# A change to a kernel

A Trainium2 kernel in raw Bass. Each change is traced through the code before it is run; then its result is given, and at the end why.

## The inputs

From the reference program:

~~~python
kernel_name = 'mk_vit_tower_postln_d2_tok_img768_r4_0d3096'
~~~

The reference program's inputs, by name, type and shape:

~~~text
x: float32 [64, 96, 96, 3]
L0_tok_W_proj: float32 [768, 192]
L0_tok_b_proj: float32 [192]
L0_tok_pos_table: float32 [36, 192]
L0_attn_W_Q: float32 [12, 192, 64]
L0_attn_b_Q: float32 [12, 64]
L0_attn_W_K: float32 [12, 192, 64]
L0_attn_b_K: float32 [12, 64]
L0_attn_W_V: float32 [12, 192, 64]
L0_attn_b_V: float32 [12, 64]
L0_attn_W_O: float32 [12, 64, 192]
L0_attn_b_O: float32 [192]
L0_ffn_gumbel_weights: float32 [3]
L0_ffn_n1l_g: float32 [192]
L0_ffn_n1l_b: float32 [192]
L0_ffn_n1s_g: float32 [192]
L0_ffn_n1s_b: float32 [192]
L0_ffn_w_qkv: float32 [192, 576]
L0_ffn_w_proj: float32 [192, 192]
L0_ffn_b_proj: float32 [192]
L0_ffn_n2l_g: float32 [192]
L0_ffn_n2l_b: float32 [192]
L0_ffn_n2s_g: float32 [192]
L0_ffn_n2s_b: float32 [192]
L0_ffn_w_fc1: float32 [192, 768]
L0_ffn_b_fc1: float32 [768]
L0_ffn_w_fc2: float32 [768, 192]
L0_ffn_b_fc2: float32 [192]
L1_attn_w_qkv: float32 [576, 192]
L1_attn_b_qkv: float32 [576]
L1_attn_w_proj: float32 [192, 192]
L1_attn_b_proj: float32 [192]
L1_ffn_router_w: float32 [192, 8]
L1_ffn_w_gate: float32 [8, 192, 192]
L1_ffn_w_up: float32 [8, 192, 192]
L1_ffn_w_down: float32 [8, 192, 192]
L1_ffn_ws_gate: float32 [192, 768]
L1_ffn_ws_up: float32 [192, 768]
L1_ffn_ws_down: float32 [768, 192]
L1_ffn_sg_w: float32 [192, 1]
L1_ffn_sg_b: float32 [1]
~~~

## The kernel

This version passes the check below. Parts that the changes do not touch are left out, as marked.

~~~python
from contextlib import ExitStack
import numpy as np
import concourse.bass as bass
import concourse.mybir as mybir
F32 = mybir.dt.float32
F32R = mybir.dt.float32r
U32 = mybir.dt.uint32
ALU = mybir.AluOpType
ACT = mybir.ActivationFunctionType
AX = mybir.AxisListType
P = 128
IMAGES, SIDE, PATCH = 64, 96, 16
SEQ = (SIDE // PATCH) ** 2
TOK = IMAGES * SEQ
D = 192
DB = D - P
PATCH_K = PATCH * PATCH * 3
HEADS = 12
HID = 768
# ... lines 20 to 25 left out
TILE = 96
TILES = 3
WIDE = UNITS * UNIT
HB = HEADS // 2
MT = 128
MW = 3 * MT
BANK = 512
STAGED = 3
POS_TILES = 9
NT = TOK // P
RING = 9
# ... lines 37 to 39 left out
class Split:
    def __init__(self, sb, name, n):
        self.n = n
        self.a_hi = sb(name + "_a_hi", [P, n], F32R)
        self.a_lo = sb(name + "_a_lo", [P, n], F32R)
        self.b_hi = sb(name + "_b_hi", [P, n], F32R)
        self.b_lo = sb(name + "_b_lo", [P, n], F32R)
class SplitX:
    def __init__(self, sb, name, n):
        self.a_hi = sb(name + "_a_hi", [P, n], F32R)
        self.a_lo = sb(name + "_a_lo", [P, n], F32R)
        self.b = sb(name + "_b", [P, n], F32R)
class GroupedWeights:
    def __init__(self, sb, name, n):
        self.n = n
        self.first_hi, self.first_lo = sb(name + "_first_hi", [P, n], F32R), sb(name + "_first_lo", [P, n], F32R)
        self.mid = sb(name + "_mid", [TILE, n], F32R)
        self.last_hi, self.last_lo = sb(name + "_last_hi", [TILE, n], F32R), sb(name + "_last_lo", [TILE, n], F32R)
class GroupedX:
    def __init__(self, sb, name, n):
        self.first, self.mid = sb(name + "_first", [P, n], F32R), sb(name + "_mid", [TILE, n], F32R)
        self.last_hi, self.last_lo = sb(name + "_last_hi", [TILE, n], F32R), sb(name + "_last_lo", [TILE, n], F32R)
# ... lines 62 to 64 left out
    for n, (weights, toks) in enumerate(pairs):
        last = nc.tensor.matmul(out, weights[:, cols], toks[:, :], start=(group == 0 and n == 0),
                                stop=(group == 2 and n == 2), skip_group_check=True)
# ... lines 68 to 87 left out
class Sems:
    def __init__(self, nc, prefix, kept):
        self._nc, self._prefix, self._made, self._kept = nc, prefix, {}, kept
# ... lines 91 to 94 left out
    def __getitem__(self, name):
        if name not in self._made:
            self._made[name] = self._nc.alloc_semaphore(name=f"{self._prefix}_{name}")
        return self._made[name]
def run_stages(nc, ctx, stages):
    block = ctx.enter_context(nc.Block())
    def emit(eng, programs):
        parts = [program(eng) for program in programs]
# ... lines 103 to 108 left out
    def _(sp):
        emit(sp, [stage[0] for stage in stages])
    @block.gpsimd
    def _(pool):
        emit(pool, [stage[1] for stage in stages])
    @block.tensor
    def _(pe):
        emit(pe, [stage[2] for stage in stages])
    @block.scalar
    def _(act):
        emit(act, [stage[3] for stage in stages])
    @block.vector
    def _(dve):
        emit(dve, [stage[4] for stage in stages])
def release(nc, kept):
# ... lines 124 to 131 stand in the diff
            self.x_a, self.x_b = self.turned_a, self.turned_b
            return
        def part(at, n):
            return room[:, at:at + n]
        self.x_hat = part(0, 3 * D).rearrange("p (t n) -> p t n", t=3)
        self.x_a, self.x_b = part(3 * D, MW), part(3 * D + MW, MW)[0:DB]
        at = 3 * D + 2 * MW
        self.stats = part(at, 18).rearrange("p (t n) -> p t n", t=3)
        self.mean_var = part(at + 18, 6).rearrange("p (t n) -> p t n", t=3)
        self.var, self.rstd = part(at + 24, 3), part(at + 27, 3)
    ROOM = 3 * D + 2 * MW + 30
    def statistics(self, dve, S):
        if self.norm is None:
            return
        dve.wait_ge(S[self.ready[0]], self.ready[1])
# ... lines 147 to 168 left out
    def turn(self, pe, S):
        if self.norm is None:
            pe.wait_ge(S[self.ready[0]], self.ready[1])
# ... lines 172 to 181 left out
    def round(self, act, S):
        nc = self.nc
        act.wait_ge(S["next_turned"], 1)
        if self.norm is not None:
            ga, gb, ba, bb = self.norm
            nc.scalar.activation(self.x_a, self.turned_a, ACT.Identity, bias=ba, scale=ga
                                 ).then_inc(S["next_affine"], 1)
            nc.scalar.activation(self.x_b, self.turned_b, ACT.Identity, bias=bb, scale=gb
                                 ).then_inc(S["next_affine"], 1)
# ... lines 191 to 198 stand in the diff
class FirstGroupedTokens(FirstTokens):
    ROOM = 3 * D + 2 * MW + 30
    def __init__(self, nc, psum, ident, neg_half, rows_, x, banks, ready, norm, room):
        self.nc, self.ident, self.neg_half, self.rows, self.ready, self.norm = nc, ident, neg_half, rows_, ready, norm
        self.x = x
        self.turned_a, self.turned_b = (psum[0:TILE, b * BANK:b * BANK + MW] for b in banks)
        self.x_hat = room[:, 0:3 * D].rearrange("p (t n) -> p t n", t=3)
        self.x_a, self.x_b = room[0:TILE, 3 * D:3 * D + MW], room[0:TILE, 3 * D + MW:3 * D + 2 * MW]
        at = 3 * D + 2 * MW
        self.stats = room[:, at:at + 18].rearrange("p (t n) -> p t n", t=3)
        self.mean_var = room[:, at + 18:at + 24].rearrange("p (t n) -> p t n", t=3)
        self.var, self.rstd = room[:, at + 24:at + 27], room[:, at + 27:at + 30]
# ... lines 211 to 217 left out
    def scale(self, act, S):
# ... lines 219 to 221 left out
        nc.scalar.activation(self.x_a, self.turned_a, ACT.Identity, bias=ba, scale=ga).then_inc(S["next_affine"], 1)
        nc.scalar.activation(self.x_b, self.turned_b, ACT.Identity, bias=bb, scale=gb).then_inc(S["next_affine"], 1)
    def round(self, act, S):
        nc, x = self.nc, self.x
        act.wait_ge(S["next_affine"], 2)
        nc.scalar.activation(x.first[0:DB, :], self.x_a[0:DB], ACT.Copy).then_inc(S["next_rounded"], 1)
        nc.scalar.activation(x.mid[DB:TILE, :], self.x_a[DB:TILE], ACT.Copy).then_inc(S["next_rounded"], 1)
        nc.scalar.activation(x.last_hi[:, :], self.x_b, ACT.Copy).then_inc(S["next_rounded"], 1)
        nc.scalar.activation(x.mid[0:32, :], self.x_a[DB:TILE], ACT.Copy).then_inc(S["next_rounded"], 1)
    def split(self, dve, S):
        x = self.x
        dve.wait_ge(S["next_rounded"], 3)
        self.nc.vector.tensor_tensor(x.first[DB:P, :], self.x_a[0:DB], x.first[0:DB, :].bitcast(F32), ALU.subtract)
        self.nc.vector.tensor_tensor(x.mid[32:DB, :], self.x_a[DB:TILE], x.mid[DB:TILE, :].bitcast(F32), ALU.subtract)
        self.nc.vector.tensor_tensor(x.last_lo[:, :], self.x_b, x.last_hi[:, :].bitcast(F32), ALU.subtract
                                     ).then_inc(S["next_split"], 1)
# ... lines 238 to 244 stand in the diff
    v_ring, vt_ring, z_ring = 5, 3, 3 * P
    def tiles_upto(g):
        return -(-WIDE * (g + 1) // P)
# ... lines 248 to 261 left out
    with Sems(nc, name, kept) as S, ExitStack() as ctx:
        def sb(nm, shape, dt=F32):
            return ctx.enter_context(nc.sbuf_tensor(f"{name}_{nm}", shape, dt))
        a_hi, a_lo, b_x = rings.a_hi, rings.a_lo, rings.b
# ... lines 266 to 278 left out
        def bank(b):
            return psum[:, b * BANK:(b + 1) * BANK]
# ... lines 281 to 284 left out
        def q_bank(c):
            return bank(0 if c % 2 == 0 else 6)[:, 0:WIDE]
        def k_bank(c):
            return bank(1 if c % 2 == 0 else 7)[:, 0:WIDE]
# ... lines 289 to 293 left out
        def group_cols(g):
            at = (g * WIDE) % (RING * P)
            return slice(at, at + WIDE)
        following = make_following(q[0][:, :, :].rearrange("p c n -> p (c n)"))
        last = per_group * (groups - 1)
        block = ctx.enter_context(nc.Block())
        @block.sync
        def _(sp):
# ... lines 302 to 310 left out
        def _(pool):
# ... lines 312 to 337 left out
            for p in range(2):
                nc.gpsimd.memset(k_diag[p][:, :, :, :].rearrange("p c a n -> p (c a n)"), 0.0
                                 ).then_inc(S["keys_cleared"], 1)
                nc.gpsimd.memset(q[p][:, :, WIDE:], 0.0).then_inc(S["pads_cleared"], 1)
# ... lines 342 to 357 left out
        def _(pe):
            def transpose_x(g):
                if g > 0:
                    pe.wait_ge(S["v_copied"], 2 * tiles_upto(g - 1))
                for n, t in enumerate(new_tiles(g)):
# ... lines 363 to 388 stand in the diff
                    elif b == 0:
                        pe.wait_ge(S["q_copied"], chunks * (g + 1))
# ... lines 391 to 403 stand in the diff
                    pe.wait_ge(S["q_copied"], chunks * (g + 1))
                    pe.wait_ge(S["k_low_copied"], chunks * (g + 1))
                    pe.wait_ge(S["k_high_copied"], chunks * (g + 1))
# ... lines 407 to 436 left out
            def project_out(t):
# ... lines 438 to 441 left out
                for c in range(chunks):
                    last = nc.tensor.matmul(out_ps, z_t[:, c, at:at + P], w_o[:, c, :],
                                            start=(c == 0), stop=(c == chunks - 1))
                last.then_inc(S["out_done"], 1)
            def odd_banks_free(k):
                if k >= 3:
                    pe.wait_ge(S["z_copied"], k - 2)
                done = min(units, max(0, k - 3)) * UNIT // P
# ... lines 450 to 457 stand in the diff
            transpose_x(1)
            pe.wait_ge(S["pads_cleared"], 2)
            for k in range(steps):
# ... lines 461 to 466 left out
                    mix(k - 3)
                if g < groups:
                    if j < 3:
# ... lines 470 to 477 stand in the diff
                        if g + 1 < groups:
                            transpose_x(g + 1)
                if k == units + 1:
                    pe.wait_ge(S["scores_taken"], units)
                    keep_going(nc, bank(2), ident, w_o[:, 0:2, :], 3)
# ... lines 483 to 492 left out
            keep_going(nc, bank(2), ident, w_o[:, 0:2, :], 2)
        @block.scalar
        def _(act):
            def round_x(g):
                ts = new_tiles(g)
                n, at = len(ts) * P, ring_span(ts)
# ... lines 499 to 504 stand in the diff
                    act.wait_ge(S["scores_done"], per_group * (g - 1))
                nc.scalar.activation(q[g % 2][:, c, 0:WIDE], q_bank(c), ACT.Identity,
                                     bias=q_bias[:, c:c + 1], scale=1 / 8).then_inc(S["q_copied"], 1)
            def copy_k_low(g, n):
                act.wait_ge(S["k_done"], chunks * g + n + 1)
# ... lines 510 to 513 left out
                nc.scalar.activation(k_diag[g % 2][0:DB, n, 0, :], k_bank(n)[0:DB, :], ACT.Identity,
                                     bias=k_bias[0:DB, n:n + 1]).then_inc(S["k_low_copied"], 1)
            def copy_v(t):
# ... lines 517 to 519 left out
                for b in range(2):
                    act.wait_ge(S["v_done"], 2 * t + b + 1)
# ... lines 522 to 570 left out
                if k == last + 2:
                    following.round(act, S)
        @block.vector
        def _(dve):
# ... lines 575 to 581 stand in the diff
            def copy_k_high(g, n):
                dve.wait_ge(S["k_done"], chunks * g + n + 1)
                if g >= 2:
                    dve.wait_ge(S["scores_done"], per_group * (g - 1))
                else:
                    dve.wait_ge(S["keys_cleared"], g + 1)
                nc.vector.tensor_scalar(k_diag[g % 2][DB:P, n, 1, :], k_bank(n)[DB:P, :],
                                        k_bias[DB:P, n:n + 1], None, ALU.add).then_inc(S["k_high_copied"], 1)
# ... lines 590 to 611 left out
            def add_residual(t):
# ... lines 613 to 617 left out
                nc.vector.bn_stats(stats[:, t, :], h_tok[:, t, :]).then_inc(S["stats_ready"], 1)
# ... lines 619 to 623 left out
            def post_norm(t):
                dve.wait_ge(S["rstd_ready"], t + 1)
                nc.vector.tensor_scalar(h_tok[:, t, :], h_tok[:, t, :], mean_var[:, t, 0:1], rstd[:, t:t + 1],
                                        ALU.subtract, ALU.mult).then_inc(S["y_ready"], 1)
# ... lines 628 to 654 left out
def narrow_stage(nc, S, ctx, psum, ident, neg_half, name, rings, following, h_tok, y_tok, w, out_ws, head_mask, qk_bias, k_bias_by_head,
# ... lines 656 to 668 left out
    last, first_tiles = per_group * (groups - 1), tiles_upto(0)
    def sb(nm, shape, dt=F32):
        return ctx.enter_context(nc.sbuf_tensor(f"{name}_{nm}", shape, dt))
    a_hi, a_lo, b_x = rings.a_hi, rings.a_lo, rings.b
# ... lines 673 to 691 left out
    def bank(b):
        return psum[:, b * BANK:(b + 1) * BANK]
    def scores_ps(k):
        two = psum[:, (2 + 2 * (k % 2)) * BANK:(4 + 2 * (k % 2)) * BANK]
# ... lines 696 to 702 left out
        at = (ts[0] % RING) * P
        return slice(at, at + len(ts) * P)
    def group_cols(g):
        at = (g * WIDE) % (RING * P)
        return slice(at, at + WIDE)
# ... lines 708 to 738 left out
    def gpsimd(pool):
# ... lines 740 to 761 left out
        for p in range(2):
            nc.gpsimd.memset(q_a[p][:, WIDE:], 0.0).then_inc(S["pads_cleared"], 1)
            nc.gpsimd.memset(q_b[p][:, :], 0.0).then_inc(S["pads_cleared"], 1)
# ... lines 765 to 792 left out
    def tensor(pe):
# ... lines 794 to 803 left out
        def project(g, c):
            if c == 2:
                pe.wait_ge(S["q_a_copied"], g + 1)
            elif g >= 1:
                pe.wait_ge(S["x_split"], g)
            cols, toks = slice(c * P, (c + 1) * P), group_cols(g)
            out = bank(c % 2)[:, 0:WIDE]
            nc.tensor.matmul(out, w.a_hi[:, cols], a_hi[:, toks], start=True, stop=False)
            nc.tensor.matmul(out, w.a_hi[:, cols], a_lo[:, toks], start=False, stop=False)
            nc.tensor.matmul(out, w.a_lo[:, cols], a_hi[:, toks], start=False, stop=False)
            nc.tensor.matmul(out, w.b_hi[:, cols], b_x[:, toks], start=False, stop=False)
            nc.tensor.matmul(out, w.b_lo[:, cols], b_x[:, toks], start=False, stop=True
                             ).then_inc(S["qk_done"], 1)
        def values(g, n):
# ... lines 818 to 832 left out
            nc.tensor.matmul(out, b_x[:, toks], w.b_lo[:, cols], start=False, stop=True
                             ).then_inc(S["v_done"], 1)
        def scores(k):
# ... lines 836 to 841 left out
            if k >= 2:
                pe.wait_ge(S["scores_taken" if bias_hk is not None else "shifted"], k - 1)
# ... lines 844 to 879 left out
        def project_out(t):
# ... lines 881 to 883 left out
            w_o = out_ws[t * len(out_ws) // NT]
# ... lines 885 to 892 left out
        pe.wait_ge(S["pads_cleared"], 4)
# ... lines 894 to 926 left out
    def scalar(act):
        def round_x(g):
# ... lines 929 to 931 left out
            if prenorm:
# ... lines 933 to 940 left out
                nc.scalar.activation(a_hi[:, at], aff_a[:, 0:n], ACT.Copy).then_inc(S["x_rounded"], 1)
                nc.scalar.activation(b_x[0:DB, at], aff_b[:, 0:n], ACT.Copy).then_inc(S["x_rounded"], 1)
            else:
                nc.scalar.activation(a_hi[:, at], bank(0)[:, 0:n], ACT.Copy).then_inc(S["x_rounded"], 1)
                nc.scalar.activation(b_x[0:DB, at], bank(1)[0:DB, 0:n], ACT.Copy
                                     ).then_inc(S["x_rounded"], 1)
        def copy_q(g, c):
# ... lines 948 to 955 left out
            else:
                ins = nc.scalar.activation(out[0:n, 0:WIDE], bank(0)[0:n, 0:WIDE], ACT.Identity,
                                           bias=qk_bias[0:n, c:c + 1], scale=0.25)
            ins.then_inc(S["q_a_copied" if c == 0 else "q_b_copied"], 1)
        def mask_keys_a(g, heads):
# ... lines 961 to 963 left out
            for h in heads:
# ... lines 965 to 967 left out
                else:
                    ins = nc.scalar.activation(out, bank(1)[:, 0:WIDE], ACT.Identity,
                                               bias=k_bias_by_head[:, h:h + 1], scale=mask)
# ... lines 971 to 1164 left out
def mlp_stage(nc, S, ctx, front, side, psum, ident, neg_half, name, xs, after, h_tok, x_tok, n_iter, w_up, b_up, w_dn, g, b_dn, b_dn_s,
              norm_large, norm_small, sorted_rows, pads_written):
    def sb(nm, shape, dt=F32):
        return ctx.enter_context(nc.sbuf_tensor(f"{name}_{nm}", shape, dt))
    w_dn_s = [sb(f"w_dn_s{n}", [P, HID // P, D // (n + 1)]) for n in range(3)]
    parts = [([(D, w_dn)], b_dn, norm_large),
# ... lines 1171 to 1196 left out
    def bank(b):
        return psum[:, b * BANK:(b + 1) * BANK]
# ... lines 1199 to 1207 left out
    def gpsimd(pool):
# ... lines 1209 to 1212 left out
        def make_residual(i, part):
            out_bias = parts[part][1]
# ... lines 1215 to 1345 left out
    def scalar(act):
# ... lines 1347 to 1354 left out
        def gelu(part, j, of):
            for n in of:
                act.wait_ge(S["up_done"], before(part, j) + n + 1)
                c = chunk_of(n) if part == 1 else n
                nc.scalar.activation(hid_step(n), bank(n % 3)[:, 0:MW], ACT.Gelu,
                                     bias=b_up[:, c:c + 1]).then_inc(S["gelu_done"], 1)
# ... lines 1361 to 1463 left out
def moe_stage(nc, kept, psum, ident, neg_half, name, rings, h_rows, rows_2, dst, w_gu, w_router, sg_bias, w_dn_shared,
# ... lines 1465 to 1468 left out
    last = iters - 1
# ... lines 1470 to 1475 left out
    with Sems(nc, name, kept) as S, ExitStack() as ctx:
        def sb(nm, shape, dt=F32):
            return ctx.enter_context(nc.sbuf_tensor(f"{name}_{nm}", shape, dt))
# ... lines 1479 to 1490 left out
        both, earlier = sb("both", [P, NT + 1, EXPERTS]), sb("earlier", [P, NT + 1, EXPERTS])
# ... lines 1492 to 1500 left out
        at_f, at = sb("at_f", [1, SLOT_TILES]), sb("at", [1, SLOT_TILES], U32)
# ... lines 1502 to 1515 left out
        def bank(b):
            return psum[:, b * BANK:(b + 1) * BANK]
# ... lines 1518 to 1529 left out
        def _(sp):
# ... lines 1531 to 1558 left out
        def _(pool):
# ... lines 1560 to 1632 left out
        def _(pe):
# ... lines 1634 to 1656 left out
            def count():
# ... lines 1658 to 1767 left out
        def _(act):
            def round_x(i):
                act.wait_ge(S["x_transposed"], i)
                x, toks = x_of(i)
                nc.scalar.activation(x.a_hi[:, toks], bank(6)[:, 0:MW], ACT.Copy).then_inc(S["x_rounded"], 1)
                nc.scalar.activation(x.b[0:DB, toks], bank(7)[0:DB, 0:MW], ACT.Copy).then_inc(S["x_rounded"], 1)
            def copy_routed(i):
# ... lines 1775 to 1777 left out
                nc.scalar.activation(routed[i % 2][:, :], bank(5)[0:10, 0:MW], ACT.Copy).then_inc(S["routed_copied"], 1)
# ... lines 1779 to 1790 left out
            def round_rows(j):
# ... lines 1792 to 1795 left out
                nc.scalar.activation(t_hi[j % 3][:, :], ps[:, 0:P], ACT.Copy).then_inc(S["t_rounded"], 1)
                nc.scalar.activation(t_b[j % 3][0:DB, :], ps[0:DB, P:2 * P], ACT.Copy).then_inc(S["t_rounded"], 1)
# ... lines 1798 to 1808 left out
            for i in range(iters):
# ... lines 1810 to 1814 left out
                nc.scalar.activation(rows_2[:, now, 0:D], h_rows[:, now, 0:D], ACT.Copy).then_inc(S["rows_copied"], 1)
            for i in range(1, ahead):
                silus(i)
            for i in range(ahead, iters):
                now = slice(3 * i, 3 * i + 3)
                nc.scalar.activation(acc[:, now, :], h_rows[:, now, 0:D], ACT.Copy).then_inc(S["residual_kept"], 1)
# ... lines 1821 to 1838 left out
        def _(dve):
            def split_x(i):
                dve.wait_ge(S["x_rounded"], 2 * i)
# ... lines 1842 to 1844 left out
                nc.vector.tensor_tensor(x.b[DB:P, toks], bank(7)[0:DB, 0:MW], x.b[0:DB, toks].bitcast(F32),
                                        ALU.subtract).then_inc(S["x_split"], 1)
# ... lines 1847 to 1957 left out
            def split_rows(j):
# ... lines 1959 to 1961 left out
                nc.vector.tensor_tensor(t_b[j % 3][DB:P, :], ps[0:DB, P:2 * P], t_b[j % 3][0:DB, :].bitcast(F32),
                                        ALU.subtract).then_inc(S["t_split"], 1)
# ... lines 1964 to 2048 left out
                add_results(i)
                finish(i)
def padded(cols, width, pad):
    return cols.rearrange("p (h r) -> p h r", r=pad)[:, :, 0:width]
# ... lines 2053 to 2068 stand in the diff
    dram, n, _ = jobs[j]
    if j >= STAGED:
        eng.wait_ge(S["weight_lo_done"], 2 * (j - STAGED + 1))
    eng.dma_start(stage_a[j % STAGED][:, 0:n], dram[0:P]).then_inc(S["weight_loaded%d" % (j % STAGED)], 16)
    for half in range(2):
        eng.dma_start(stage_b[j % STAGED][half * DB:(half + 1) * DB, 0:n], dram[P:D]
                      ).then_inc(S["weight_loaded%d" % (j % STAGED)], 16)
def round_one(nc, eng, S, stage_a, stage_b, jobs, j):
    _, n, parts = jobs[j]
    eng.wait_ge(S["weight_loaded%d" % (j % STAGED)], 48 * (j // STAGED + 1))
# ... lines 2079 to 2087 stand in the diff
    batches = [[0], [1]] + [[t, t + 1] for t in range(2, NT, 2)]
    with Sems(nc, name, kept) as S, ExitStack() as ctx:
        def sb(nm, shape, dt=F32):
            return ctx.enter_context(nc.sbuf_tensor(f"{name}_{nm}", shape, dt))
# ... lines 2092 to 2095 left out
        stage_a = [sb(f"stage_a{p}", [P, 768]) for p in range(STAGED)]
        stage_b = [sb(f"stage_b{p}", [P, 768]) for p in range(STAGED)]
        warm = sb("warm", [P, D])
        half = chunks // 2
# ... lines 2100 to 2108 left out
        def _(sp):
# ... lines 2110 to 2139 left out
        def _(pe):
# ... lines 2141 to 2143 left out
            for t in range(NT):
# ... lines 2145 to 2147 left out
                if t >= banks:
                    pe.wait_ge(S["embedded"], t - banks + 1)
                for c in range(chunks):
                    if t == 0 and c % half == 0:
                        pe.wait_ge(S[f"half_loaded{c // half}"], 32)
# ... lines 2153 to 2159 left out
        def _(dve):
            nc.vector.memset(warm[:, :], 1.0).then_inc(S["warm_ready"], 1)
            for t in range(NT):
# ... lines 2163 to 2171 left out
                nc.vector.tensor_tensor(h_tok[:, t, :], out_bank(t), pos[:, t % POS_TILES, :], ALU.add
                                        ).then_inc(S["embedded"], 1)
# ... lines 2174 to 2178 left out
        def _(act):
# ... lines 2180 to 2187 left out
        def _(pool):
            prep["gpsimd"](pool)
            remainder_weight_jobs(nc, nc.gpsimd, pool, S, stage_a, stage_b, jobs)
class SideWeights:
    def __init__(self, nc, S, sb, name, parts, loads):
        self.nc, self.S, self.parts, self.loads, self.steps = nc, S, parts, loads, len(parts)
        widest = max(n for _, _, _, n in parts)
        self.raw_a = [sb(f"{name}_raw_a{p}", [P, widest]) for p in range(2)]
        self.raw_b = [sb(f"{name}_raw_b{p}", [P, widest]) for p in range(2)]
        grouped = [n for w, _, _, n in parts if isinstance(w, GroupedWeights)]
        self.raw_mid = [sb(f"{name}_raw_mid{p}", [TILE, max(grouped)]) for p in range(2)] if grouped else None
# ... lines 2199 to 2202 left out
    def load_down(self, sp):
        for dst, src in self.loads:
            sp.dma_start(dst, src).then_inc(self.S["down_loaded"], 16)
# ... lines 2206 to 2209 left out
    def load_step(self, sp, i):
        if i >= 2:
            sp.wait_ge(self.S["split"], 2 * (i - 1))
        _, dram, at, n = self.parts[i]
        cols, loaded = slice(at, at + n), self.S[f"raw_loaded{i % 2}"]
        if self.is_grouped(i):
            for raw, first, count in ((self.raw_a, 0, P), (self.raw_mid, P, TILE), (self.raw_b, P + TILE, TILE)):
                sp.dma_start(raw[i % 2][0:count, 0:n], dram[first:first + count, cols]).then_inc(loaded, 16)
            return
        sp.dma_start(self.raw_a[i % 2][:, 0:n], dram[0:P, cols]).then_inc(loaded, 16)
        for half in range(2):
            sp.dma_start(self.raw_b[i % 2][half * DB:(half + 1) * DB, 0:n], dram[P:D, cols]).then_inc(loaded, 16)
    def round_step(self, act, i):
        nc, (w, _, at, n) = self.nc, self.parts[i]
        cols = slice(at, at + n)
        act.wait_ge(self.S[f"raw_loaded{i % 2}"], 48 * (i // 2 + 1))
        if self.is_grouped(i):
            nc.scalar.activation(w.mid[:, cols], self.raw_mid[i % 2][:, 0:n], ACT.Copy).then_inc(self.S["rounded"], 1)
            nc.scalar.activation(w.first_hi[:, cols], self.raw_a[i % 2][:, 0:n], ACT.Copy).then_inc(self.S["rounded"], 1)
# ... lines 2229 to 2231 left out
        nc.scalar.activation(w.a_hi[:, cols], self.raw_a[i % 2][:, 0:n], ACT.Copy).then_inc(self.S["rounded"], 1)
        nc.scalar.activation(w.b_hi[:, cols], self.raw_b[i % 2][:, 0:n], ACT.Copy).then_inc(self.S["rounded"], 1)
    def split_a(self, pool, i):
        nc, (w, _, at, n) = self.nc, self.parts[i]
        cols = slice(at, at + n)
        if self.is_grouped(i):
            nc.gpsimd.memset(w.first_lo[:, cols].bitcast(F32), 0.0).then_inc(self.S["low_cleared"], 1)
            pool.wait_ge(self.S["rounded"], self.rounded_upto(i))
            nc.gpsimd.tensor_tensor(w.last_lo[:, cols], self.raw_b[i % 2][0:TILE, 0:n], w.last_hi[:, cols].bitcast(F32),
                                    ALU.subtract).then_inc(self.S["split"], 1)
            return
        nc.gpsimd.memset(w.b_lo[:, cols].bitcast(F32), 0.0).then_inc(self.S["low_cleared"], 1)
        pool.wait_ge(self.S["rounded"], self.rounded_upto(i))
        nc.gpsimd.tensor_tensor(w.a_lo[:, cols], self.raw_a[i % 2][:, 0:n], w.a_hi[:, cols].bitcast(F32),
                                ALU.subtract).then_inc(self.S["split"], 1)
    def split_b(self, pool, i):
        nc, (w, _, at, n) = self.nc, self.parts[i]
        cols = slice(at, at + n)
        if self.is_grouped(i):
            low = slice(0, TILE - DB)
            nc.gpsimd.tensor_tensor(w.mid[low, cols], self.raw_mid[i % 2][low, 0:n], w.mid[low, cols].bitcast(F32),
                                    ALU.subtract)
            pool.wait_ge(self.S["low_cleared"], i + 1)
            nc.gpsimd.tensor_tensor(w.first_lo[0:DB, cols], self.raw_a[i % 2][0:DB, 0:n],
                                    w.first_hi[0:DB, cols].bitcast(F32), ALU.subtract).then_inc(self.S["split"], 1)
            return
# ... lines 2258 to 2264 stand in the diff
    def tiles(a, p):
        view = a.rearrange("(i t p) d -> i p t d", t=3, p=p)
        return lambda i: view[i]
    with top:
        def sb(nm, shape, dt=F32):
            return top.enter_context(nc.sbuf_tensor(nm, shape, dt))
        psum = top.enter_context(nc.psum_tensor("psum", [P, 8 * BANK], F32))
        ident = sb("ident", [P, P])
        h_rows = sb("h_rows", [P, NT, ROW])
        h_tok = h_rows[:, :, 0:D]
        neg_half = sb("neg_half", [P, TILES])
        columns, vectors = sb("columns", [P, 45]), sb("vectors", [P, 3 * D + 4])
        norm_a, norm_b = columns[:, 0:8], columns[0:DB, 8:16]
        q_bias1, k_bias1, bv_cols1, b_up2 = (columns[:, 16 + 6 * n:22 + 6 * n] for n in range(4))
# ... lines 2279 to 2289 left out
        rings = SplitX(sb, "ring", RING * P)
        with ExitStack() as early:
            def esb(nm, shape, dt=F32):
                return early.enter_context(nc.sbuf_tensor(nm, shape, dt))
            w_o2, w_o2s = esb("w_o2", [P, 2, D]), esb("w_o2s", [P, 2, D])
            w_qkv2_split = Split(esb, "w_qkv2", 3 * D)
            w_dn2 = esb("w_dn2", [P, 6, D])
            b_dn2s = esb("b_dn2s", [P, D])
            first = early.enter_context(ExitStack())
            def fsb(nm, shape, dt=F32):
                return first.enter_context(nc.sbuf_tensor(nm, shape, dt))
# ... lines 2301 to 2310 stand in the diff
                distance_neg = ssb("distance_neg", [QP, SEQ])
                head_mask8 = ssb("head_mask8", [P, 8])
                loads = [(vectors[:, 0:3 * D + 4], rows(vectors_dram, P))]
                at = 0
                for t in (w_o1, w_o2, w_o3):
                    n = t.shape[1]
# ... lines 2317 to 2324 stand in the diff
                    nc.gpsimd.iota(distance[:, :], pattern=[[1, SEQ]], base=0, channel_multiplier=-1,
                                   allow_small_or_imprecise_dtypes=True).then_inc(S["const_ready"], 1)
                    nc.gpsimd.iota(iota8[:, :], pattern=[[1, EXPERTS]], base=0, channel_multiplier=0,
# ... lines 2328 to 2332 left out
                def tensor(pe):
                    pe.wait_ge(S["small_loaded"], 16 * len(loads))
                    for c in range(6):
                        last = nc.tensor.matmul(psum[:, 3 * BANK:3 * BANK + D],
                                                bv_cols1[:, c:c + 1].to_broadcast([P, P]), w_o1[:, c, :],
# ... lines 2338 to 2371 left out
                def vector(dve):
# ... lines 2373 to 2387 left out
                    for t, b in ((out_bias1, 3), (out_bias3, 4)):
                        dve.wait_ge(S["value_bias_done"], b - 2)
                        nc.vector.tensor_tensor(t[:, :], psum[:, b * BANK:b * BANK + D], t[:, :],
# ... lines 2391 to 2399 left out
                    sp.wait_ge(S["bias_row_placed"], 16)
                def out_bias_ready(pool):
                    pool.wait_ge(S["out_biases_ready"], 1)
# ... lines 2403 to 2409 stand in the diff
                return (norm_a[:, n:n + 1], norm_b[:, n:n + 1], norm_a[:, n + 1:n + 2],
                        norm_b[:, n + 1:n + 2])
            def grouped_norm_cols(n):
                return (columns[0:TILE, n:n + 1], columns[0:TILE, 8 + n:9 + n], columns[0:TILE, n + 1:n + 2],
# ... lines 2414 to 2420 stand in the diff
            x1_tok = esb("x1_tok", [P, NT, D])
            mlp_x, room = GroupedX(esb, "mlp_x", MW), esb("room", [P, FirstTokens.ROOM])
            first_of_mlp = FirstGroupedTokens(nc, psum, ident, neg_half, x1_tok, mlp_x, (0, 1), ("attn_added", 3),
                                              grouped_norm_cols(4), room)
            first_of_attn3 = FirstTokens(nc, psum, ident, neg_half, h_tok, rings, (6, 7), ("y_ready", 3))
            first_of_moe = FirstTokens(nc, psum, ident, neg_half, h_tok, rings, (0, 1), ("y_ready", 3))
            with Sems(nc, "attn2", kept) as S2, Sems(nc, "mlp", kept) as S_mlp, Sems(nc, "side2", kept) as S_side, \
                    ExitStack() as ctx:
                parts = [(w_up2, w_fc1, at, D) for at in range(0, HID, D)]
                parts += [(w_qkv3_split, w_qkv3, at, D) for at in range(0, 3 * D, D)] + [(w_router, w_router_dram, 0, 10)]
                side2 = SideWeights(nc, S_side, esb, "side2", parts,
                                    [(w_dn2[:, :, :], w_fc2.rearrange("(c p) n -> p c n", p=P))])
                attn2 = narrow_stage(nc, S2, ctx, psum, ident, neg_half, "attn2", rings, first_of_mlp, h_tok, x1_tok,
# ... lines 2434 to 2443 left out
        with ExitStack() as late:
            def lsb(nm, shape, dt=F32):
                return late.enter_context(nc.sbuf_tensor(nm, shape, dt))
# ... lines 2447 to 2463 left out
def kernel(x, L0_tok_W_proj, L0_tok_b_proj, L0_tok_pos_table, L0_attn_W_Q, L0_attn_b_Q, L0_attn_W_K,
# ... lines 2465 to 2523 left out
    for name, value in host.items():
        a = np.ascontiguousarray(value)
        arrays["in_" + name] = a
        args[name] = nc.dram_tensor("in_" + name, a.shape, mybir.dt.from_np(a.dtype),
                                    kind="ExternalInput").ap()
# ... lines 2529 to 2534 left out
~~~

## The check

Each version is built for the chip and then run in the instruction-level simulator with its race detector on. The run must end, and the outputs must be finite and agree with the reference within bounds. A version can fail by a data race, a semaphore race, a deadlock, NaN or inf, wrong values, a read of memory that it has not written, or a refusal by the build. The simulator fills memory that was never written with NaN and refuses most reads of bytes that still belong to an earlier tile. The race detector takes semaphore waits and drains, with what follows from them, as order. Queue order serves between TensorE's matmuls and transposes, except in the row-tile case below; on another engine it does not order a compute instruction's write after an earlier compute instruction's read, whatever the distance. It also counts as data races, when nothing orders them, two engines on one PSUM bank and 32-partition quadrant, reads included; two matmuls from different row tiles of one tiling mode into one bank and quadrant; and two Pool instructions in which different Q7 cores both read or both write the same 16 partitions, the cores being counted from each operand's start partition. A wait on an engine's compute instruction covers its earlier compute instructions. Most reads of SBUF or PSUM bytes last written under another tensor's name are refused, padding included.

## Change 1, to the kernel above

~~~diff
--- before.py
+++ after.py
@@ -124,8 +124,9 @@
     nc.clear_and_free_semaphores(kept)
     nc.all_engine_barrier()
 class FirstTokens:
-    def __init__(self, nc, psum, ident, neg_half, rows_, x, banks, ready, norm=None, room=None):
+    def __init__(self, nc, psum, ident, neg_half, rows_, x, banks, ready, norm=None, room=None, b_upper=None):
         self.nc, self.ident, self.neg_half, self.rows, self.ready, self.norm = nc, ident, neg_half, rows_, ready, norm
+        self.b_upper = b_upper
         self.a_hi, self.a_lo, self.b = (t[:, 0:MW] for t in (x.a_hi, x.a_lo, x.b))
         self.turned_a, self.turned_b = (psum[0:p, b * BANK:b * BANK + MW] for p, b in zip((P, DB), banks))
         if norm is None:
@@ -191,8 +192,10 @@
             act.wait_ge(S["next_affine"], 2)
         nc.scalar.activation(self.a_hi, self.x_a, ACT.Copy).then_inc(S["next_rounded"], 1)
         nc.scalar.activation(self.b[0:DB, :], self.x_b, ACT.Copy).then_inc(S["next_rounded"], 1)
+        if self.b_upper is not None:
+            nc.scalar.activation(self.b_upper[DB:P, 0:MW], self.x_b, ACT.Copy).then_inc(S["next_rounded"], 1)
     def split(self, dve, S):
-        dve.wait_ge(S["next_rounded"], 2)
+        dve.wait_ge(S["next_rounded"], 2 if self.b_upper is None else 3)
         self.nc.vector.tensor_tensor(self.a_lo, self.x_a, self.a_hi.bitcast(F32), ALU.subtract)
         self.nc.vector.tensor_tensor(self.b[DB:P, :], self.x_b, self.b[0:DB, :].bitcast(F32), ALU.subtract
                                      ).then_inc(S["next_split"], 1)
@@ -238,7 +241,7 @@
 def keep_going(nc, out, ident, constants, times):
     for _ in range(times):
         nc.tensor.matmul(out[:, 0:2 * D], ident[:, :], constants, start=True, stop=True)
-def wide_stage(nc, kept, small, psum, ident, neg_half, name, rings, make_following, h_tok, w_q, w_k, w_v, w_o, bias, q_bias, k_bias, out_bias):
+def wide_stage(nc, kept, small, psum, ident, neg_half, name, rings, b_upper, make_following, h_tok, w_q, w_k, w_v, w_o, bias, q_bias, k_bias, out_bias):
     groups, units = TOK // WIDE, TOK // UNIT
     per_group, chunks = units // groups, 6
     steps = units + 3
@@ -363,26 +366,27 @@
                     nc.tensor.transpose(bank(0)[:, n * P:(n + 1) * P], h_tok[:, t, 0:P], ident[:, :])
                     last = nc.tensor.transpose(bank(1)[0:DB, n * P:(n + 1) * P], h_tok[:, t, P:D], ident[:, :])
                 last.then_inc(S["x_transposed"], 1)
-            def project(g, kind, c):
+            def project(g, c):
                 if c == 0 and g >= 1:
                     pe.wait_ge(S["x_split"], g)
-                if c >= 2 and kind == 0:
+                if c >= 2:
                     pe.wait_ge(S["q_copied"], chunks * g + c - 1)
-                elif c >= 2:
                     pe.wait_ge(S["k_low_copied"], chunks * g + c - 1)
                     pe.wait_ge(S["k_high_copied"], chunks * g + c - 1)
-                w, cols, toks = (w_q, w_k)[kind], slice(c * P, (c + 1) * P), group_cols(g)
-                out = (q_bank, k_bank)[kind](c)
-                nc.tensor.matmul(out, w.a_hi[:, cols], a_hi[:, toks], start=True, stop=False)
-                nc.tensor.matmul(out, w.a_hi[:, cols], a_lo[:, toks], start=False, stop=False)
-                nc.tensor.matmul(out, w.a_lo[:, cols], a_hi[:, toks], start=False, stop=False)
-                nc.tensor.matmul(out, w.b_hi[:, cols], b_x[:, toks], start=False, stop=False)
-                nc.tensor.matmul(out, w.b_lo[:, cols], b_x[:, toks], start=False, stop=True
-                                 ).then_inc(S["k_done" if kind else "q_done"], 1)
+                cols, toks = slice(c * P, (c + 1) * P), group_cols(g)
+                for w, out in ((w_q, q_bank(c)), (w_k, k_bank(c))):
+                    nc.tensor.matmul(out, w.a_hi[:, cols], a_hi[:, toks], start=True, stop=False)
+                    nc.tensor.matmul(out, w.a_hi[:, cols], a_lo[:, toks], start=False, stop=False)
+                    nc.tensor.matmul(out, w.a_lo[:, cols], a_hi[:, toks], start=False, stop=False)
+                    nc.tensor.matmul(out, w.b_hi[:, cols], b_x[:, toks], start=False, stop=False)
+                nc.tensor.matmul(q_bank(c), w_q.b_lo[0:DB, cols], b_x[0:DB, toks], start=False, stop=True
+                                 ).then_inc(S["q_done"], 1)
+                nc.tensor.matmul(k_bank(c), w_k.b_lo[DB:P, cols], b_upper[DB:P, toks], start=False, stop=True
+                                 ).then_inc(S["k_done"], 1)
             def values(t):
                 g = min(o for o in range(groups) if t < tiles_upto(o))
                 at = (t % RING) * P
-                toks = slice(at, at + P)
+                toks, half = slice(at, at + P), HID // 2
                 for b in range(2):
                     if t > new_tiles(g)[0]:
                         pe.wait_ge(S["v_copied"], 2 * (t - 1) + b + 1)
@@ -391,13 +395,15 @@
                     else:
                         pe.wait_ge(S["k_low_copied"], chunks * (g + 1))
                         pe.wait_ge(S["k_high_copied"], chunks * (g + 1))
-                    cols, out = slice(b * 384, (b + 1) * 384), bank(b)[:, 0:384]
+                    cols, out = slice(b * half, (b + 1) * half), bank(b)[:, 0:half]
                     nc.tensor.matmul(out, a_hi[:, toks], w_v.a_hi[:, cols], start=True, stop=False)
                     nc.tensor.matmul(out, a_lo[:, toks], w_v.a_hi[:, cols], start=False, stop=False)
                     nc.tensor.matmul(out, a_hi[:, toks], w_v.a_lo[:, cols], start=False, stop=False)
                     nc.tensor.matmul(out, b_x[:, toks], w_v.b_hi[:, cols], start=False, stop=False)
-                    nc.tensor.matmul(out, b_x[:, toks], w_v.b_lo[:, cols], start=False, stop=True
-                                     ).then_inc(S["v_done"], 1)
+                nc.tensor.matmul(bank(0)[:, 0:half], b_x[0:DB, toks], w_v.b_lo[0:DB, 0:half], start=False, stop=True
+                                 ).then_inc(S["v_done"], 1)
+                nc.tensor.matmul(bank(1)[:, 0:half], b_upper[DB:P, toks], w_v.b_lo[DB:P, half:HID],
+                                 start=False, stop=True).then_inc(S["v_done"], 1)
             def scores(k):
                 g, u = k // per_group, k % per_group
                 if u == 0:
@@ -450,8 +456,7 @@
                 if done:
                     pe.wait_ge(S["attn_added"], done)
             for c in range(chunks):
-                project(0, 0, c)
-                project(0, 1, c)
+                project(0, c)
             for t in new_tiles(0):
                 values(t)
             small["tensor"](pe)
@@ -470,8 +475,7 @@
                         for c in (2 * j, 2 * j + 1):
                             if c % 2:
                                 odd_banks_free(k)
-                            project(g, 0, c)
-                            project(g, 1, c)
+                            project(g, c)
                     else:
                         for t in new_tiles(g):
                             values(t)
@@ -499,6 +503,7 @@
                 act.wait_ge(S["x_transposed"], g)
                 nc.scalar.activation(a_hi[:, at], bank(0)[:, 0:n], ACT.Copy).then_inc(S["x_rounded"], 1)
                 nc.scalar.activation(b_x[0:DB, at], bank(1)[0:DB, 0:n], ACT.Copy).then_inc(S["x_rounded"], 1)
+                nc.scalar.activation(b_upper[DB:P, at], bank(1)[0:DB, 0:n], ACT.Copy).then_inc(S["x_rounded"], 1)
             def copy_q(g, c):
                 act.wait_ge(S["q_done"], chunks * g + c + 1)
                 if g >= 2:
@@ -575,7 +580,7 @@
             def split_x(g):
                 ts = new_tiles(g)
                 n, at = len(ts) * P, ring_span(ts)
-                dve.wait_ge(S["x_rounded"], 2 * g)
+                dve.wait_ge(S["x_rounded"], 3 * g)
                 nc.vector.tensor_tensor(a_lo[:, at], bank(0)[:, 0:n], a_hi[:, at].bitcast(F32), ALU.subtract)
                 nc.vector.tensor_tensor(b_x[DB:P, at], bank(1)[0:DB, 0:n], b_x[0:DB, at].bitcast(F32), ALU.subtract
                                         ).then_inc(S["x_split"], 1)
@@ -2053,16 +2058,13 @@
 def split_views(w, at, n, width=None, pad=None):
     out = [t[:, at:at + n] for t in (w.a_hi, w.a_lo, w.b_hi, w.b_lo)]
     return [padded(t, width, pad) for t in out] if pad else out
-def part_views(src, first, n, width):
-    cols = src[:, first:first + n]
-    return cols.rearrange("p (h e) -> p h e", e=width) if width else cols
 def remainder_weight_jobs(nc, which, eng, S, stage_a, stage_b, jobs):
     for j, (_, n, parts) in enumerate(jobs):
-        for stage, view, p in ((stage_a, 0, P), (stage_b, 2, DB)):
+        for stage, view in ((stage_a, 0), (stage_b, 2)):
             eng.wait_ge(S["weight_hi_done"], 2 * j + (2 if view else 1))
-            for first, count, views, width in parts:
-                last = which.tensor_tensor(views[view + 1][0:p],
-                                           part_views(stage[j % STAGED], first, count, width)[0:p],
+            for first, count, views, low_rows in parts:
+                p = low_rows if view else P
+                last = which.tensor_tensor(views[view + 1][0:p], stage[j % STAGED][0:p, first:first + count],
                                            views[view][0:p].bitcast(F32), ALU.subtract)
             last.then_inc(S["weight_lo_done"], 1)
 def load_one(eng, S, stage_a, stage_b, jobs, j):
@@ -2079,9 +2081,8 @@
     if j == 0:
         eng.wait_ge(S["pads_cleared"], PADS)
     for stage, view in ((stage_a, 0), (stage_b, 2)):
-        for first, count, views, width in parts:
-            last = nc.scalar.activation(views[view], part_views(stage[j % STAGED], first, count, width),
-                                        ACT.Copy)
+        for first, count, views, _ in parts:
+            last = nc.scalar.activation(views[view], stage[j % STAGED][:, first:first + count], ACT.Copy)
         last.then_inc(S["weight_hi_done"], 1)
 def embed_stage(nc, kept, following, psum, name, patches_t, tok_w, pos_rows, b_rows, h_tok, jobs, prepare):
     chunks, banks = PATCH_K // P, 6
@@ -2258,7 +2259,7 @@
         pool.wait_ge(self.S["low_cleared"], i + 1)
         nc.gpsimd.tensor_tensor(w.b_lo[0:DB, cols], self.raw_b[i % 2][0:DB, 0:n], w.b_hi[0:DB, cols].bitcast(F32),
                                 ALU.subtract).then_inc(self.S["split"], 1)
-PADS = 4
+PADS = 1
 def build(nc, x, tok_w, tok_b, pos, wq1, wk1, wv1, w_qkv2, w_fc1, w_fc2, w_qkv3, columns_dram,
           vectors_dram, w_out_dram, w_gu_dram, w_router_dram, w_down, ws_down, sorted_rows, results, out):
     top, kept, late_kept = ExitStack(), [], []
@@ -2301,10 +2302,11 @@
             w_o1 = fsb("w_o1", [P, 6, D])
             bias1 = fsb("bias1", [QP, SEQ])
             w_q1, w_k1, w_v1 = (Split(fsb, n, HID) for n in ("w_q1", "w_k1", "w_v1"))
-            def plain(w, n):
-                return [(0, n, split_views(w, 0, n), None)]
+            b_upper = fsb("b_upper", [P, RING * P], F32R)
+            def plain(w, n, low_rows=P):
+                return [(0, n, split_views(w, 0, n), low_rows)]
             jobs = [(wq1, HID, plain(w_q1, HID)), (wk1, HID, plain(w_k1, HID)),
-                    (wv1, HID, plain(w_v1, HID)), (w_qkv2, 3 * D, plain(w_qkv2_split, 3 * D))]
+                    (wv1, HID, plain(w_v1, HID)), (w_qkv2, 3 * D, plain(w_qkv2_split, 3 * D, DB))]
             later = {}
             def prepare(S, ssb):
                 distance = ssb("distance", [QP, SEQ])
@@ -2317,8 +2319,7 @@
                     loads.append((t[:, :, :], w_out_dram.rearrange("c p n -> p c n")[:, at:at + n, :]))
                     at += n
                 def gpsimd(pool):
-                    for w in (w_q1, w_k1, w_v1, w_qkv2_split):
-                        nc.gpsimd.memset(w.b_lo[DB:P, :].bitcast(F32), 0.0).then_inc(S["pads_cleared"], 1)
+                    nc.gpsimd.memset(w_qkv2_split.b_lo[DB:P, :].bitcast(F32), 0.0).then_inc(S["pads_cleared"], 1)
                     pool.wait_ge(S["pads_cleared"], PADS)
                     nc.gpsimd.memset(ident[:, :], 0.0).then_inc(S["const_ready"], 1)
                     nc.gpsimd.memset(neg_half[:, :], -0.5)
@@ -2403,7 +2404,7 @@
                 later.update({"sync": sync, "tensor": tensor, "vector": vector, "gpsimd": out_bias_ready})
                 return {"load": load, "load_columns": load_columns, "scale_columns": scale_columns,
                         "vector_start": vector_start, "gpsimd": gpsimd}
-            first_of_attn1 = FirstTokens(nc, psum, ident, neg_half, h_tok, rings, (6, 7), ("embedded", 3))
+            first_of_attn1 = FirstTokens(nc, psum, ident, neg_half, h_tok, rings, (6, 7), ("embedded", 3), b_upper=b_upper)
             embed_stage(nc, kept, first_of_attn1, psum, "embed", x, tok_w.rearrange("(c p) n -> p c n", p=P), pos, rows(tok_b, P),
                         h_tok, jobs, prepare)
             def norm_cols(n):
@@ -2414,7 +2415,7 @@
                         columns[0:TILE, 9 + n:10 + n])
             def first_of_attn2(room):
                 return FirstTokens(nc, psum, ident, neg_half, h_tok, rings, (0, 1), ("y_ready", 3), norm_cols(0), room)
-            wide_stage(nc, kept, later, psum, ident, neg_half, "attn1", rings, first_of_attn2, h_tok, w_q1, w_k1, w_v1, w_o1, bias1, q_bias1,
+            wide_stage(nc, kept, later, psum, ident, neg_half, "attn1", rings, b_upper, first_of_attn2, h_tok, w_q1, w_k1, w_v1, w_o1, bias1, q_bias1,
                        k_bias1, out_bias1)
             first.close()
             w_up2 = GroupedWeights(esb, "w_up2", HID)
~~~

### Trace

1. The diff, in order.
 - `FirstTokens.__init__` gains `b_upper`; `round` gains a third ACT copy into `b_upper[DB:P, 0:MW]`; `split` waits 3 on `next_rounded`.
 - `wide_stage` takes `b_upper`.
 - `project(g, c)` now covers q and k: four full matmuls into each bank, then one 64-row matmul each.
 - `values` gets two 64-row matmuls after the b loop, into banks 0 and 1.
 - Both callers of `project` change.
 - `round_x` gains a third copy; `split_x` waits `3 * g`.
 - `part_views` goes, and the fourth field of each entry of a job's `parts` becomes `low_rows`.
 - `PADS` is 1, with one memset kept. `b_upper` is `[P, 1152]` F32R. Calls pass it on.

2. `FirstTokens`. Does every object have the attribute that `round` reads? `self.b_upper = b_upper` precedes the early `return` of `if norm is None`. `FirstGroupedTokens` has its own `__init__`, `round` and `split`, and its `split` keeps waiting 3 for its own increments. Only `first_of_attn1` passes the buffer, so it raises `next_rounded` to 3 and waits 3; the others stay at 2 and 2.

3. The new copy reads `x_b`, which is `psum[0:64]` in bank 7, columns 0 to 383, and writes partitions 64 to 127 of SBUF: 64 partitions on each side, 384 columns on each side. ScalarE may read PSUM. DVE then reads the same bank and quadrants. With a wait of 2, ACT and DVE could have met in bank 7; the 3 covers the last ACT read.

4. `round_x` and `split_x`. Group 0 comes from the embed stage, so g starts at 1. After g=1 the count is 3 and DVE waits 3; at g=2, 6 and 6; at the last group, 3g and 3g. The third ACT read of bank 1 thus ends before `split_x` reads it. PE waits `x_split >= g` before `project(g, 0)`, and that increment follows DVE's wait on all three ACT writes, so `b_upper` is ordered for PE by the same chain as `a_hi`.

5. Ring reuse: can ACT overwrite `b_upper` columns that PE still reads? ACT waits `x_transposed >= g`; the transposes for g are issued by PE after the values of g-1. TensorE matmuls complete in program order, and that wait covers the earlier ones. `b_upper` is indexed by the same `at` and `toks` as `b_x`, with equal width 1152. Hence its slots retire exactly with those of `b_x`.

6. First reads of `b_upper`: group 0 reads `group_cols(0)` and the values of tiles below `tiles_upto(0)`. The embed stage writes three tiles, 384 columns, the same range it writes in `a_hi` and `b`. Rows 0 to 63 are never written; are they read? Both readers slice `b_upper[DB:P, toks]`. No unwritten byte is touched.

7. Values of the product. `b_x` holds x_hi in rows 0:64 and x_lo in 64:128, and `b_hi` holds the weight twice because both halves of `stage_b` load `dram[P:D]`. The remainder term must be w_lo * x_hi. For q: `w_q.b_lo[0:DB]` by `b_x[0:DB]`. For k: `w_k.b_lo[DB:P]` by `b_upper[DB:P]`, a copy of x_hi. For values: columns 0:384 from the low half, 384:768 from the upper. All terms remain, each once.

8. Who writes `b_lo[DB:P]` of w_q1, w_k1 and w_v1 now that the memsets are gone? `p = low_rows if view else P` with `low_rows=P` gives 128 rows: `stage_b[0:128] - b_hi[0:128]`. `eng.wait_ge(S["weight_hi_done"], 2 * j + 2)` covers ACT's rounding, and ACT had waited 48 on the load, all three DMAs. For w_qkv2 `DB` leaves the upper rows to the surviving memset, as its full-height reader in `narrow_stage` needs. All Pool operands start at partition 0, so each Q7 core keeps its own partitions.

9. `pads_cleared` in this stage: the printed code gives one increment, and Pool and `round_one` wait `PADS` = 1. The wide and attn2 stages build their own `Sems`, so their waits of 2 and 4 count other memsets. `padded` remains for `split_views`. Every printed job comes from `plain`, width None before, so dropping `part_views` changes no view. A use in left-out lines cannot be checked.

10. Row tiles. Rows 0:64 and 64:128 are two row tiles of one mode, and the Trainium skill's PSUM page states that two such writes into one bank and quadrant collide. q ends use row 0 in banks 0 and 6; k ends use row 64 in banks 1 and 7. At c=0 that is 0 and 1, at c=1 it is 6 and 7, at c=2 0 and 1 again. Does `values` break the pairing? Its low half goes to `bank(0)`, its upper to `bank(1)`: bank 0 sees only row tile 0, bank 1 only row tile 64. The other matmuls of `project` and `values` span 128 rows. In banks 6 and 7, other users are partly left out; `odd_banks_free` stands before each odd c in the loop.

11. Accumulation. Each bank gets `start=True` on its first full matmul, then 64-row matmuls with `start=False` over the same outputs. The clearing reaches only its own bank, so open q and k groups do not disturb each other. N is WIDE or 384, within 512 columns. Operand pairs share start partition 0 or 64, which are legal row positions.

12. Waits in `project`. For c=2, g=0: q, low and high all >= 1, the copies of c=0 from banks 0 and 1; c=5 waits 4, the copies through c=3. Bank reuse is safe. Can the earlier k waits deadlock? The k matmuls of c-2 are already issued, so `k_done` reaches their count. It would stick if ACT copied q of c before k_low of c-2; the ACT loop is left out, so this is not decided by printed lines, though nothing printed suggests such an order.

13. `values`: for the first tile b=0 waits for all q copies and b=1 for all k copies; later tiles wait `2 * (t - 1) + b + 1`. At t=1 those are 1 and 2, both given by tile 0's copies. `v_done` reaches 2t+1 after bank 0 and 2t+2 after bank 1, matching ACT's `2 * t + b + 1`. ACT may read bank 0 while PE writes bank 1, a separate bank.

14. Space: `b_upper` adds 4608 bytes per partition; the wide stage's total cannot be formed from printed lines. It sits in `first` and is closed with it after `wide_stage`, past its last reader.

15. Weighing. No fault was found. The riskiest access is the row-64 matmul into bank 1 beside row-0 matmuls, closed by `nc.tensor.matmul(bank(1)[:, 0:half], b_upper[DB:P, toks], ...)` keeping tile and bank paired. The remaining risks are unseen users of banks 6 and 7, the ACT copy order and SBUF room. The forecast is a pass.

Verdict before the run: it passes the check (chance of passing: 84 in 100).

### Result

The version passed the check. It also gave the right result on a Trainium2 chip.

## Why change 1 passed

A near version failed with a data race:

~~~text
RaceCondition: Serialization hazard (Pool instruction with Q7 core 4 reading SBUF partitions 64-79 then Pool instruction with Q7 core 0 reading SBUF partitions 64-79): the earlier instruction is Pool instruction #14 and engine Pool is only synchronized with Pool instructions through #9 when the current instruction issues; two Q7 cores both reading, or both writing, the same 16 SBUF partitions at the same time can corrupt data and hang the Pool engine (seen on trn2 hardware). Make the Pool engine wait for the earlier instruction's completion before it issues the current one.
Earlier instruction:
[cut]
~~~

From that version to this one:

~~~diff
--- before.py
+++ after.py
@@ -2061,10 +2061,10 @@
 def remainder_weight_jobs(nc, which, eng, S, stage_a, stage_b, jobs):
     for j, (_, n, parts) in enumerate(jobs):
-        for stage, view, p in ((stage_a, 0, P), (stage_b, 2, DB)):
+        for stage, view in ((stage_a, 0), (stage_b, 2)):
             eng.wait_ge(S["weight_hi_done"], 2 * j + (2 if view else 1))
-            for first, count, views, low in parts:
-                at = low if view else 0
-                last = which.tensor_tensor(views[view + 1][at:at + p], stage[j % STAGED][at:at + p, first:first + count],
-                                           views[view][at:at + p].bitcast(F32), ALU.subtract)
+            for first, count, views, low_rows in parts:
+                p = low_rows if view else P
+                last = which.tensor_tensor(views[view + 1][0:p], stage[j % STAGED][0:p, first:first + count],
+                                           views[view][0:p].bitcast(F32), ALU.subtract)
             last.then_inc(S["weight_lo_done"], 1)
 def load_one(eng, S, stage_a, stage_b, jobs, j):
@@ -2304,10 +2304,8 @@
             w_q1, w_k1, w_v1 = (Split(fsb, n, HID) for n in ("w_q1", "w_k1", "w_v1"))
             b_upper = fsb("b_upper", [P, RING * P], F32R)
-            def plain(w, n, upper_from=None):
-                upper_from = n if upper_from is None else upper_from
-                spans = ((0, upper_from, 0), (upper_from, n - upper_from, DB))
-                return [(at, count, split_views(w, at, count), low) for at, count, low in spans if count]
-            jobs = [(wq1, HID, plain(w_q1, HID)), (wk1, HID, plain(w_k1, HID, 0)),
-                    (wv1, HID, plain(w_v1, HID, HID // 2)), (w_qkv2, 3 * D, plain(w_qkv2_split, 3 * D))]
+            def plain(w, n, low_rows=P):
+                return [(0, n, split_views(w, 0, n), low_rows)]
+            jobs = [(wq1, HID, plain(w_q1, HID)), (wk1, HID, plain(w_k1, HID)),
+                    (wv1, HID, plain(w_v1, HID)), (w_qkv2, 3 * D, plain(w_qkv2_split, 3 * D, DB))]
             later = {}
             def prepare(S, ssb):
~~~

The change now needs the remainder of `b_lo` in rows 64 to 127, for k and for the upper half of v. The near version wrote it with `at = low if view else 0`, so k's `stage_b` operands started at partition 64, while the preceding `stage_a` operands started at 0 and spanned 128. Counted from the operand's start, core 4 reads partitions 64-79 in the latter and core 0 reads them in the former. That is what the message names; the likely pair is k's `stage_a` subtract followed by its `stage_b` subtract. The `eng.wait_ge(S["weight_hi_done"], ...)` between them waits for ScalarE's rounding, not for the earlier Pool instruction.

The passing version computes all 128 rows from partition 0: `p = low_rows if view else P`, `views[view + 1][0:p]`. Each core then meets only its own 16 partitions in every remainder job. `low_rows=P` also writes the rows whose memsets went, and `DB` keeps the zeros of `w_qkv2_split`. The rule comes from the check's text and the message.

The one Pool operand printed in this stage that still starts at 64, the memset of `w_qkv2_split.b_lo[DB:P, :]`, is followed by `pool.wait_ge(S["pads_cleared"], PADS)`.

The trace in hindsight. Step 8 decided it on the Pool side, step 10 on the row tiles. Step 8 is false in one clause: "All Pool operands start at partition 0". The surviving memset `w_qkv2_split.b_lo[DB:P, :]` starts at 64, so cores 0 to 3 write partitions 64-127; the wait for `pads_cleared` at 1 orders it before later Pool work. The remainder subtracts do start at 0, which is the fact that matters. The recounted numbers hold: waits of 3g, 1 at c=2, 4 at c=5, and 4608 bytes. Steps 10, 12 and 14 left users of banks 6 and 7, ScalarE's copy order and SBUF room to unseen lines; the pass settles these for the simulator, and the chip run gave the right result.

To carry over. When a Pool instruction is moved to rows 64 to 127, count the Q7 cores from its new start partition against the Pool instructions around it. A wait on another engine's semaphore does not by itself show that the earlier Pool instruction has completed.
